# A change to a kernel

A Trainium2 kernel in raw Bass. Each change is traced through the code before it is run; then its result is given, and at the end why.

## The inputs

The reference program's inputs, by name, type and shape:

~~~text
L0_attn_x: float32 [2, 1024, 512]
L0_attn_W_in: float32 [512, 512]
L0_attn_W_out: float32 [512, 512]
L0_attn_log_A: float32 [32, 16]
L0_attn_W_dt: float32 [32, 512]
L0_attn_b_dt: float32 [32]
L0_ffn_w1: float32 [1365, 512]
L0_ffn_w3: float32 [1365, 512]
L0_ffn_w2: float32 [512, 1365]
L1_attn_q_kernel: float32 [16, 512, 128]
L1_attn_kv_kernel: float32 [2, 8, 512, 128]
L1_attn_out_kernel: float32 [16, 128, 512]
L1_attn_q_norm_scale: float32 [128]
L1_attn_k_norm_scale: float32 [128]
L1_ffn_router_weight: float32 [8, 512]
L1_ffn_gate_up_proj: float32 [8, 704, 512]
L1_ffn_down_proj: float32 [8, 512, 352]
L1_ffn_sh_gate_w: float32 [1408, 512]
L1_ffn_sh_up_w: float32 [1408, 512]
L1_ffn_sh_down_w: float32 [512, 1408]
L1_ffn_shared_gate_w: float32 [1, 512]
~~~

## The kernel

This version passes the check below. Parts that the changes do not touch are left out, as marked.

~~~python
from contextlib import ExitStack
import concourse.bass as bass
from concourse import mybir
F32 = mybir.dt.float32
F32R = mybir.dt.float32r
ALU = mybir.AluOpType
ACT = mybir.ActivationFunctionType
AX = mybir.AxisListType
P = 128
D = 512
KD = D // P
TOK = 2048
SEQ = 1024
BLK = 512
NB = TOK // BLK
TPB = BLK // P
NT = TOK // P
LN_EPS = 1e-5
class Sems:
    def __init__(self, nc, ctx, prefix):
        self.nc, self.prefix, self.made = nc, prefix, {}
        ctx.callback(self.clear)
# ... lines 23 to 26 left out
    def clear(self):
# ... lines 28 to 36 stand in the diff
        self.st, self.mv, self.ve, self.r, self.sh = sb("st", 6), sb("mv", 2), sb("ve", 1), sb("r", 1), sb("sh", 1)
        self.st2, self.mv2, self.ve2, self.r2 = sb("st2", 6), sb("mv2", 2), sb("ve2", 1), sb("r2", 1)
        self.nhalf = sb("nhalf", 1)
    def sem(self, n):
        return self.s(f"{self.name}_{n}")
    def yt(self, b, t):
        return self.y[:, TPB * b + t, :]
    def xb(self, b):
        return self.x[:, TPB * (b % self.slots):TPB * (b % self.slots) + TPB, :]
    def x_load(self, sp, b):
# ... lines 47 to 50 left out
        sp.dma_start(self.xb(b), self.x_src[BLK * b:BLK * (b + 1), :].rearrange("(t p) d -> p t d", p=P)) \
            .then_inc(self.sem(f"x_loaded{b % self.slots}"), 16)
    def x_store(self, sp, b):
# ... lines 54 to 137 stand in the diff
    return mm
HEADS = 32
FFN1_CHUNKS = 11
def recurrence_phase(nc, io, keep):
    xT_hi, xT_lo, y, ident = keep["xT_hi"], keep["xT_lo"], keep["y"], keep["ident"]
    with ExitStack() as ctx:
        s = Sems(nc, ctx, "rec")
        sb = lambda n, shape, dt=F32: ctx.enter_context(nc.sbuf_tensor("rec_" + n, shape, dt))
        ps = lambda n, shape: ctx.enter_context(nc.psum_tensor("rec_" + n, shape, F32))
# ... lines 147 to 158 left out
        x = sb("x", [P, TPB, D])
# ... lines 160 to 171 stand in the diff
            def x_in(b):
# ... lines 173 to 189 left out
            for b in range(NB):
                for _k in range(3 if b < NB - 1 else FFN1_CHUNKS - 9):
# ... lines 192 to 197 left out
                    sp.dma_start(absw[:, n % 2, 2, :], io["ffn_d"][n]).then_inc(s(f"absw{n % 2}"), 16)
                    n += 1
# ... lines 200 to 221 stand in the diff
                dve.wait_ge(s(f"x_in{b}"), 16)
                pre.x_stats(dve, b)
# ... lines 224 to 231 left out
            def scan(b, c):
                dve.wait_ge(s("xp"), KD * b + c + 1)
                dve.wait_ge(s("a"), KD * b + c + 1)
                if b % (SEQ // BLK) and c == 0:
                    dve.wait_ge(s("carry"), b)
                dve.tensor_tensor_scan(xp(b, c), a[:, c, :], xp(b, c),
                                       carry[:, c:c + 1] if b % (SEQ // BLK) else 0.0, ALU.mult, ALU.add) \
                    .then_inc(s("ys"), 1)
# ... lines 240 to 263 left out
                              wdt_hi[:, :, 0:HEADS].bitcast(F32), ALU.subtract).then_inc(s("wz_lo"), 1)
# ... lines 265 to 274 stand in the diff
                split_ys(b, (0, 1))
# ... lines 276 to 305 stand in the diff
            def abs_sums():
                n = chunk[0]
                if n == FFN1_CHUNKS:
                    return
                chunk[0] += 1
                act.wait_ge(s(f"absw{n % 2}"), 32 * (n // 2 + 1))
                for w in range(3):
                    act.activation(absw[:, n % 2, w, :], absw[:, n % 2, w, :], ACT.Abs,
                                   accum_out=keep["abs_sum"][:, w, n:n + 1]).then_inc(s("abs_sum"), 1)
# ... lines 315 to 348 left out
            def y_out(b, tiles):
                for t in tiles:
                    n = TPB * b + t
                    act.wait_ge(s("ps_out"), n + 1)
                    act.activation(y[:, n, :], ps_out[:, n % 2, :], ACT.Copy).then_inc(s("y_out"), 1)
# ... lines 354 to 379 left out
            for b in range(NB):
                for c in range(KD):
                    act.wait_ge(s("ys"), KD * b + c + 1)
                    if b >= 1 and c == 0:
                        act.wait_ge(s("ps_out"), TPB * b)
# ... lines 385 to 413 stand in the diff
                q = KD * b + c
                if c == 0:
                    pe.wait_ge(pre.sem("xT_lo"), TPB * (b + 1))
# ... lines 417 to 420 left out
                bb, cc = slice(BLK * b, BLK * (b + 1)), slice(P * c, P * (c + 1))
# ... lines 422 to 426 left out
                pe.wait_ge(pre.sem("xT_lo"), TPB * (b + 1))
# ... lines 428 to 443 left out
            def out_product(b, tiles):
                for t in tiles:
                    n = TPB * b + t
                    if t == 0:
                        pe.wait_ge(s("ys_lo"), KD * (b + 1))
                        pe.wait_ge(s("wout_lo"), 1)
                    if n >= 2:
                        pe.wait_ge(s("y_out"), n - 1)
                    tt = slice(P * t, P * (t + 1))
                    passes(pe, ps_out[:, n % 2, :], [(l[:, c, tt], r[:, c, :]) for c in range(KD) for l, r in
                                                     ((ys_hi, wout_hi), (ys_hi, wout_lo), (ys_lo, wout_hi))]) \
                        .then_inc(s("ps_out"), 1)
# ... lines 456 to 464 left out
            for c in range(KD):
                mm = pe.transpose(ps_dt[:, HEADS * c:HEADS * (c + 1)], lnexp[:, P * c:P * (c + 1)],
# ... lines 467 to 475 left out
            dt_product(1)
# ... lines 477 to 495 stand in the diff
GRAN = 32
CPG = 3
class Swiglu:
    def __init__(self, nc, ctx, s, name, io_gu, io_d, n_chunks, ternary, keep, x_src, x_dst, last_phase):
# ... lines 500 to 506 stand in the diff
        self.raw_gu, self.raw_d = sb("raw_gu", [P, CPG, 2 * D]), sb("raw_d", [P, CPG, D])
# ... lines 508 to 515 left out
        self.h_hi, self.h_lo = sb("h_hi", [P, CPG, BLK], F32R), sb("h_lo", [P, CPG, BLK], F32R)
# ... lines 517 to 526 stand in the diff
            with eng.Fori(1, self.groups - 1) as g:
                body(g, False, False)
        else:
            for g in range(1, self.groups - 1):
# ... lines 531 to 547 stand in the diff
            sp.wait_ge(self.s("h"), CPG * n - CPG)
        src = self.io_coef
# ... lines 550 to 554 left out
    def sp_program(self, sp):
# ... lines 556 to 565 stand in the diff
            for b in range(NB):
                if not self.ternary:
                    if b + 1 < NB:
                        self.load_coef(sp, g, b + 1)
# ... lines 570 to 602 stand in the diff
        dve.tensor_tensor(self.wd_lo[:, 0:size, :], self.raw_d[:, 0:size, :],
                          self.wd_hi[:, 0:size, :].bitcast(F32), ALU.subtract).then_inc(self.s("wd_split"), 1)
    def tern_op(self, dve, dst, src, w, tern_no, done):
        th, nth = self.scale[:, w:w + 1], self.scale[:, 3 + w:4 + w]
        tmp = self.tern[:, D * (tern_no % 2):D * (tern_no % 2) + D]
        dve.tensor_scalar(tmp, src, nth, -1.0, ALU.is_ge, ALU.add).then_inc(self.s("tern"), 1)
        dve.wait_ge(self.s("tern"), tern_no)
# ... lines 610 to 621 stand in the diff
    def gu_products(self, pe, g, b, c, first):
        s, q = self.s, self.qn(g, b, c)
# ... lines 624 to 630 stand in the diff
        for w, out, done in ((0, self.ps_g, "gate"), (1, self.ps_u, "up")):
# ... lines 632 to 637 left out
            passes(pe, out[:, slot, :], terms).then_inc(s(done), 1)
    def d_products(self, pe, g, b, size):
# ... lines 640 to 647 stand in the diff
                pe.wait_ge(s("acc"), m - 1)
            tt = slice(P * t, P * (t + 1))
            terms = []
            for c in range(size):
                terms += [(self.h_hi[:, c, tt], self.wd_hi[:, c, :]), (self.h_lo[:, c, tt], self.wd_hi[:, c, :])]
                if not self.ternary:
                    terms.append((self.h_hi[:, c, tt], self.wd_lo[:, c, :]))
            passes(pe, self.ps_d[:, t % 2, :], terms).then_inc(s("down"), 1)
# ... lines 656 to 662 stand in the diff
                    self.gu_products(pe, g, b, 1, first)
# ... lines 664 to 666 left out
                self.gu_products(pe, g, b, 0, first)
# ... lines 668 to 674 stand in the diff
                if last and not self.last_phase and b >= 2:
                    self.norm.turn(pe, b - 2, ident, (2, 3))
# ... lines 677 to 685 stand in the diff
        slot = q % 2 if isinstance(g, int) else (CPG * b + c) % 2
# ... lines 687 to 691 left out
    def split_hi(self, act, g, b, c, size):
        s, q, n = self.s, self.qn(g, b, c), NB * g + b
        slot = q % 2 if isinstance(g, int) else (CPG * b + c) % 2
        act.wait_ge(s("ps_read" if self.ternary else "h"), q + 1)
        if not (isinstance(n, int) and n < 1):
            act.wait_ge(s("down"), TPB * n)
        act.activation(self.h_hi[:, c, :], self.h[:, slot, :], ACT.Copy).then_inc(s("h_hi"), 1)
# ... lines 699 to 711 stand in the diff
                            nm.hi(act, b - 2, (0, 1))
# ... lines 713 to 721 left out
                    if b == NB - 1 and not last and not self.ternary:
# ... lines 723 to 734 stand in the diff
        dve.wait_ge(s("silu"), q + 1)
        dve.wait_ge(s("up"), q + 1)
# ... lines 737 to 744 left out
    def split_lo(self, dve, g, b, c):
        s, q = self.s, self.qn(g, b, c)
        slot = q % 2 if isinstance(g, int) else (CPG * b + c) % 2
# ... lines 748 to 756 stand in the diff
                dve.tensor_copy(yt, self.ps_d[:, t % 2, :]).then_inc(s("acc"), 1)
            else:
                dve.tensor_tensor(yt, self.ps_d[:, t % 2, :], yt, ALU.add).then_inc(s("acc"), 1)
# ... lines 760 to 772 stand in the diff
                            if last and norms and b >= 2:
# ... lines 774 to 779 left out
                        if last and norms and b >= 2:
                            nm.lo(dve, b - 2, (0, 1))
# ... lines 782 to 788 stand in the diff
                        if c == 1 and last and b >= 1:
# ... lines 790 to 792 left out
                        if c == size - 1 and last and norms and b >= 1:
# ... lines 794 to 829 stand in the diff
                        nm.y_rstd(pool, b - 1)
                    if not self.ternary:
# ... lines 832 to 836 left out
                        pool.tensor_tensor(self.h[:, slot, :], self.h[:, slot, :], self.coef[:, b % 2, c, :],
                                           ALU.mult).then_inc(s("h"), 1)
                if last and b >= 1:
                    nm.x_add(pool, b - 1)
# ... lines 841 to 850 stand in the diff
# ... lines 851 to 889 left out
def experts_phase(nc, io, keep):
    NL = 10
    with ExitStack() as ctx:
# ... lines 893 to 895 left out
        sb = lambda n, shape, dt=F32: ctx.enter_context(nc.sbuf_tensor("moe_" + n, shape, dt))
# ... lines 897 to 906 left out
        ident = keep["ident"]
# ... lines 908 to 1007 left out
KVH, GRP, HD = 8, 2, 128
BT = SEQ // P
WT = 3
# ... lines 1011 to 1014 left out
def attention_phase(nc, io, keep):
    with ExitStack() as ctx:
        s = Sems(nc, ctx, "att")
        sb = lambda n, shape, dt=F32: ctx.enter_context(nc.sbuf_tensor("att_" + n, shape, dt))
        ps = lambda n, shape: ctx.enter_context(nc.psum_tensor("att_" + n, shape, F32))
        xT_hi, xT_lo, y, ident = keep["xT_hi"], keep["xT_lo"], keep["y"], keep["ident"]
        raw_w, raw_o = sb("raw_w", [P, KD, D]), sb("raw_o", [P, GRP, D])
        w_hi, w_lo = sb("w_hi", [P, KD, D], F32R), sb("w_lo", [P, KD, D], F32R)
# ... lines 1023 to 1026 left out
        qkv = sb("qkv", [P, 2, D])
        sq = sb("sq", [P, 3 * HD])
        ss, ms, r = sb("ss", [P, 3]), sb("ms", [P, 3]), sb("r", [P, 4, 3])
        nhalf = sb("nhalf", [P, 3])
# ... lines 1031 to 1035 left out
        mx, nb_, sm, ri = sb("mx", [P, 2, GRP]), sb("nb", [P, 2, GRP]), sb("sm", [P, 2, GRP]), sb("ri", [P, 2, GRP])
# ... lines 1037 to 1046 stand in the diff
                for i in range(NT):
# ... lines 1048 to 1067 left out
        def _(sp):
# ... lines 1069 to 1088 left out
                load_o(k)
# ... lines 1090 to 1096 stand in the diff
            norm.const(pool)
            pool.memset(nhalf[:], -0.5).then_inc(s("nhalf"), 1)
            pool.memset(y[:], 0.0).then_inc(s("y_zero"), 1)
            pool.wait_ge(s("nhalf"), 1)
            def step(k, i, lagged):
# ... lines 1102 to 1119 left out
                for b, at in NORM_AT.items():
                    if isinstance(k, int) and (k, i) == at:
                        norm.y_rstd(pool, b)
# ... lines 1123 to 1131 stand in the diff
# ... lines 1132 to 1139 left out
            def step(k, i, lagged):
# ... lines 1141 to 1228 left out
                    dve.tensor_tensor(y[:, j, :], ps_o[:], y[:, j, :], ALU.add).then_inc(s("acc"), 1)
                for b, at in NORM_AT.items():
                    if isinstance(k, int) and (k, i) == at:
                        norm.y_stats(dve, b)
                        norm.y_shift(dve, b)
                        norm.x_stats(dve, b)
# ... lines 1235 to 1247 stand in the diff
                now = lagged(0)
# ... lines 1249 to 1272 left out
                if now:
                    _, n = now
# ... lines 1275 to 1281 stand in the diff
                pt = lagged(PT_LAG)
# ... lines 1283 to 1306 left out
                        norm.y_norm(act, b)
# ... lines 1308 to 1316 stand in the diff
                if i == 0:
# ... lines 1318 to 1324 stand in the diff
                if now and i:
                    project(k, i, now[1])
                tn = lagged(TURN_LAG)
                if tn:
# ... lines 1329 to 1331 left out
                    for h in range(3):
                        mm = pe.transpose(ps_t[:, P * h:P * (h + 1)], rot[:, j % 2, P * h:P * (h + 1)], ident[:])
# ... lines 1334 to 1384 left out
def build(nc, io):
    with ExitStack() as ctx:
        sb = lambda n, shape, dt=F32: ctx.enter_context(nc.sbuf_tensor(n, shape, dt))
        keep = {
            "ident": sb("ident", [P, P]),
            "xT_hi": sb("xT_hi", [P, KD, TOK], F32R),
            "xT_lo": sb("xT_lo", [P, KD, TOK], F32R),
            "y": sb("y", [P, NT, D]),
            "abs_sum": sb("abs_sum", [P, 3, FFN1_CHUNKS]),
# ... lines 1394 to 1414 left out
    up = np.concatenate([gu[:, I_MOE:].reshape(-1, D), f["L1_ffn_sh_up_w"]])
# ... lines 1416 to 1418 left out
    qkv = np.stack([np.concatenate([q[2 * k], q[2 * k + 1], kv[0, k], kv[1, k]], axis=1) for k in range(KVH)])
    qkv = qkv.reshape(KVH, KD, P, 4 * HD).transpose(0, 2, 1, 3)
# ... lines 1421 to 1444 left out
def kernel(**inputs):
# ... lines 1446 to 1451 left out
    io = {k: nc.dram_tensor("in_" + k, a.shape, F32, kind="ExternalInput").ap() for k, a in arrays.items()}
    io["x_mid"] = nc.dram_tensor("x_mid", (TOK, D), F32, kind="Internal").ap()
    io["coef"] = nc.dram_tensor("coef", (4 * MOE_CHUNKS, TOK), F32, kind="Internal").ap()
# ... lines 1455 to 1458 left out
~~~

## The check

Each version is built for the chip and then run in the instruction-level simulator with its race detector on. The run must end, and the outputs must be finite and agree with the reference within bounds. A version can fail by a data race, a semaphore race, a deadlock, NaN or inf, wrong values, a read of memory that it has not written, or a refusal by the build. The simulator fills memory that was never written with NaN and refuses most reads of bytes that still belong to an earlier tile.

## Change 1, to the kernel above

~~~diff
--- before.py
+++ after.py
@@ -28,9 +28,9 @@
         self.nc.clear_and_free_semaphores(list(self.made.values()))
         self.nc.all_engine_barrier()
 class BlockNorm:
-    def __init__(self, nc, ctx, name, sem, y, x, xT_hi, xT_lo, turned, x_src, x_dst, y_done):
+    def __init__(self, nc, ctx, name, sem, y, x, xT_hi, xT_lo, banks, x_src, x_dst, y_done):
         self.nc, self.s, self.name = nc, sem, name
-        self.y, self.x, self.xT_hi, self.xT_lo, self.turned = y, x, xT_hi, xT_lo, turned
+        self.y, self.x, self.xT_hi, self.xT_lo, self.banks = y, x, xT_hi, xT_lo, banks
         self.x_src, self.x_dst, self.y_done = x_src, x_dst, y_done
         self.slots = x.shape[1] // TPB if x is not None else 0
         sb = lambda n, w: ctx.enter_context(nc.sbuf_tensor(f"{name}_{n}", [P, TPB, w], F32))
@@ -54,84 +54,130 @@
         sp.wait_ge(self.sem("x_new"), TPB * (b + 1))
         sp.dma_start(self.x_dst[BLK * b:BLK * (b + 1), :].rearrange("(t p) d -> p t d", p=P), self.xb(b)) \
             .then_inc(self.sem(f"x_stored{b % self.slots}"), 16)
+    def x_store_tiles(self, sp, b):
+        for t in range(TPB):
+            n = TPB * b + t
+            sp.wait_ge(self.sem("x_new"), n + 1)
+            sp.dma_start(self.x_dst[P * n:P * (n + 1), :], self.xb(b)[:, t, :]).then_inc(self.sem("x_stored_tiles"), 16)
     def stores_done(self, sp):
         for k in range(self.slots):
-            sp.wait_ge(self.sem(f"x_stored{k}"), 16 * len(range(k, NB, self.slots)))
+            sp.wait_ge(self.sem(f"x_stored{k}"), 16 * len(range(k, NB - 1, self.slots)))
+        sp.wait_ge(self.sem("x_stored_tiles"), 16 * TPB)
     def const(self, pool):
         pool.memset(self.nhalf[:], -0.5).then_inc(self.sem("nhalf"), 1)
-    def _stats(self, dve, b, src, st, mv, ve, tag, ready=None):
-        for t in range(TPB):
-            if ready:
-                dve.wait_ge(self.sem(ready), TPB * b + t + 1)
+    def _stats(self, dve, b, src, st, mv, ve, tag, ready, tiles):
+        end = TPB * b + tiles[-1] + 1
+        for t in tiles:
+            ready(TPB * b + t)
             dve.bn_stats(st[:, t, :], src(t)).then_inc(self.sem(tag + "_part"), 1)
-        dve.wait_ge(self.sem(tag + "_part"), TPB * (b + 1))
-        for t in range(TPB):
+        dve.wait_ge(self.sem(tag + "_part"), end)
+        for t in tiles:
             dve.bn_aggr(mv[:, t, :], st[:, t, :]).then_inc(self.sem(tag + "_mv"), 1)
-        dve.wait_ge(self.sem(tag + "_mv"), TPB * (b + 1))
-        dve.tensor_scalar(ve[:], mv[:, :, 1:2], LN_EPS, None, ALU.add).then_inc(self.sem(tag + "_var"), 1)
-    def _rstd(self, pool, b, ve, r, tag):
+        dve.wait_ge(self.sem(tag + "_mv"), end)
+        ts = slice(tiles[0], tiles[-1] + 1)
+        dve.tensor_scalar(ve[:, ts, :], mv[:, ts, 1:2], LN_EPS, None, ALU.add) \
+            .then_inc(self.sem(tag + "_var"), len(tiles))
+    def _rstd(self, pool, b, ve, r, tag, tiles):
         if b == 0:
             pool.wait_ge(self.sem("nhalf"), 1)
-        pool.wait_ge(self.sem(tag + "_var"), b + 1)
-        pool.tensor_tensor(r[:], ve[:], self.nhalf[:], ALU.pow).then_inc(self.sem(tag + "_rstd"), 1)
-    def y_stats(self, dve, b):
-        self.y_done(dve, b)
-        self._stats(dve, b, lambda t: self.yt(b, t), self.st, self.mv, self.ve, "y")
-    def y_rstd(self, pool, b):
-        self._rstd(pool, b, self.ve, self.r, "y")
-    def y_shift(self, dve, b):
-        dve.wait_ge(self.sem("y_rstd"), b + 1)
-        dve.scalar_tensor_tensor(out=self.sh[:], in0=self.mv[:, :, 0:1], scalar=-1.0, in1=self.r[:],
-                                 op0=ALU.mult, op1=ALU.mult).then_inc(self.sem("y_shift"), 1)
-    def y_norm(self, act, b):
-        act.wait_ge(self.sem("y_shift"), b + 1)
-        for t in range(TPB):
+        pool.wait_ge(self.sem(tag + "_var"), TPB * b + tiles[-1] + 1)
+        ts = slice(tiles[0], tiles[-1] + 1)
+        pool.tensor_tensor(r[:, ts, :], ve[:, ts, :], self.nhalf[:, ts, :], ALU.pow) \
+            .then_inc(self.sem(tag + "_rstd"), len(tiles))
+    def y_stats(self, dve, b, tiles=range(TPB)):
+        self._stats(dve, b, lambda t: self.yt(b, t), self.st, self.mv, self.ve, "y",
+                    lambda n: self.y_done(dve, n), tiles)
+    def y_rstd(self, pool, b, tiles=range(TPB)):
+        self._rstd(pool, b, self.ve, self.r, "y", tiles)
+    def y_shift(self, dve, b, tiles=range(TPB)):
+        dve.wait_ge(self.sem("y_rstd"), TPB * b + tiles[-1] + 1)
+        ts = slice(tiles[0], tiles[-1] + 1)
+        dve.scalar_tensor_tensor(out=self.sh[:, ts, :], in0=self.mv[:, ts, 0:1], scalar=-1.0, in1=self.r[:, ts, :],
+                                 op0=ALU.mult, op1=ALU.mult).then_inc(self.sem("y_shift"), len(tiles))
+    def y_norm(self, act, b, tiles=range(TPB)):
+        act.wait_ge(self.sem("y_shift"), TPB * b + tiles[-1] + 1)
+        for t in tiles:
             act.activation(self.yt(b, t), self.yt(b, t), ACT.Identity, bias=self.sh[:, t, :],
                            scale=self.r[:, t, :]).then_inc(self.sem("y_normed"), 1)
-    def x_add(self, pool, b):
+    def x_add(self, pool, b, tiles=range(TPB)):
         pool.wait_ge(self.sem(f"x_loaded{b % self.slots}"), 16 * (b // self.slots + 1))
-        for t in range(TPB):
+        for t in tiles:
             pool.wait_ge(self.sem("y_normed"), TPB * b + t + 1)
             pool.tensor_tensor(self.xb(b)[:, t, :], self.xb(b)[:, t, :], self.yt(b, t), ALU.add) \
                 .then_inc(self.sem("x_new"), 1)
-    def x_stats(self, dve, b):
-        self._stats(dve, b, lambda t: self.xsrc(b, t), self.st2, self.mv2, self.ve2, "x",
-                    None if self.x is None else "x_new")
+    def x_stats(self, dve, b, tiles=range(TPB)):
+        def ready(n):
+            if self.x is not None:
+                dve.wait_ge(self.sem("x_new"), n + 1)
+        self._stats(dve, b, lambda t: self.xsrc(b, t), self.st2, self.mv2, self.ve2, "x", ready, tiles)
     def xsrc(self, b, t):
         return self.xb(b)[:, t, :] if self.x is not None else self.yt(b, t)
-    def x_rstd(self, pool, b):
-        self._rstd(pool, b, self.ve2, self.r2, "x")
-    def x_norm(self, dve, b):
-        dve.wait_ge(self.sem("x_rstd"), b + 1)
-        for t in range(TPB):
+    def x_rstd(self, pool, b, tiles=range(TPB)):
+        self._rstd(pool, b, self.ve2, self.r2, "x", tiles)
+    def x_norm(self, dve, b, tiles=range(TPB)):
+        dve.wait_ge(self.sem("x_rstd"), TPB * b + tiles[-1] + 1)
+        for t in tiles:
             dve.tensor_scalar(self.yt(b, t), self.xsrc(b, t), self.mv2[:, t, 0:1], self.r2[:, t, :],
                               ALU.subtract, ALU.mult).then_inc(self.sem("x_normed"), 1)
+    def bank(self, b, t):
+        banks = self.banks(b)
+        return banks[t % len(banks)]
     def turn(self, pe, b, ident, tiles=range(TPB)):
-        nbank = self.turned.shape[1]
         for t in tiles:
             n = TPB * b + t
             pe.wait_ge(self.sem("x_normed"), n + 1)
-            if n >= nbank:
-                pe.wait_ge(self.sem("xT_lo"), n - nbank + 1)
+            reuse = n - t if t < len(self.banks(b)) else n - len(self.banks(b)) + 1
+            if reuse:
+                pe.wait_ge(self.sem("xT_lo"), reuse)
             for c in range(KD):
-                mm = pe.transpose(self.turned[:, n % nbank, P * c:P * (c + 1)], self.yt(b, t)[:, P * c:P * (c + 1)],
-                                  ident[:])
+                mm = pe.transpose(self.bank(b, t)[:, P * c:P * (c + 1)], self.yt(b, t)[:, P * c:P * (c + 1)], ident[:])
             mm.then_inc(self.sem("turned"), 1)
-    def _turned(self, n):
-        return self.turned[:, n % self.turned.shape[1], :].rearrange("p (c t) -> p c t", c=KD)
+    def _turned(self, b, t):
+        return self.bank(b, t).rearrange("p (c t) -> p c t", c=KD)
     def hi(self, act, b, tiles=range(TPB)):
         for t in tiles:
             n = TPB * b + t
             act.wait_ge(self.sem("turned"), n + 1)
-            act.activation(self.xT_hi[:, :, P * n:P * (n + 1)], self._turned(n), ACT.Copy) \
+            act.activation(self.xT_hi[:, :, P * n:P * (n + 1)], self._turned(b, t), ACT.Copy) \
                 .then_inc(self.sem("xT_hi"), 1)
     def lo(self, dve, b, tiles=range(TPB)):
         for t in tiles:
             n = TPB * b + t
             dve.wait_ge(self.sem("xT_hi"), n + 1)
-            dve.tensor_tensor(self.xT_lo[:, :, P * n:P * (n + 1)], self._turned(n),
+            dve.tensor_tensor(self.xT_lo[:, :, P * n:P * (n + 1)], self._turned(b, t),
                               self.xT_hi[:, :, P * n:P * (n + 1)].bitcast(F32), ALU.subtract) \
                 .then_inc(self.sem("xT_lo"), 1)
+    def dve_tiles(self, dve, b, before=None):
+        norms = self.xT_hi is not None
+        for t in range(TPB + 2):
+            if t < TPB:
+                if before:
+                    before(t)
+                self.y_stats(dve, b, (t,))
+                self.y_shift(dve, b, (t,))
+            if norms and 1 <= t <= TPB:
+                self.x_stats(dve, b, (t - 1,))
+                self.x_norm(dve, b, (t - 1,))
+            if norms and t >= 2:
+                self.lo(dve, b, (t - 2,))
+    def pool_tiles(self, pool, b):
+        norms = self.xT_hi is not None
+        for t in range(TPB + 1):
+            if t < TPB:
+                self.y_rstd(pool, b, (t,))
+            if norms and t >= 1:
+                self.x_rstd(pool, b, (t - 1,))
+            if t < TPB:
+                self.x_add(pool, b, (t,))
+    def act_tiles(self, act, b, before=None):
+        norms = self.xT_hi is not None
+        for t in range(TPB + 2):
+            if t < TPB:
+                if before:
+                    before(t)
+                self.y_norm(act, b, (t,))
+            if norms and t >= 2:
+                self.hi(act, b, (t - 2,))
 def passes(pe, out, terms):
     for i, (lhsT, rhs) in enumerate(terms):
         mm = pe.matmul(out, lhsT, rhs, start=(i == 0), stop=(i == len(terms) - 1))
@@ -160,12 +206,14 @@
         absw = sb("absw", [P, 2, 3, BLK])
         raw_dt = absw[:, 0, 0, :].rearrange("p (c h) -> p c h", c=KD)
         ps_xp, ps_dt, ps_dtb = ps("ps_xp", [P, 2, BLK]), ps("ps_dt", [P, BLK]), ps("ps_dtb", [P, BLK])
-        ps_out, ps_t1, ps_t2 = ps("ps_out", [P, 2, D]), ps("ps_t1", [P, 1, D]), ps("ps_t2", [P, 1, D])
+        ps_out, ps_t = ps("ps_out", [P, 2, D]), ps("ps_t", [P, 2, D])
         def xp(b, c):
             return raw[:, b % 2, BLK * c:BLK * (c + 1)]
-        pre = BlockNorm(nc, ctx, "pre", s, y, None, xT_hi, xT_lo, ps_t1, None, None, None)
-        post = BlockNorm(nc, ctx, "post", s, y, x, xT_hi, xT_lo, ps_t2, io["x"], io["x_mid"],
-                         lambda dve, b: dve.wait_ge(s("y_out"), TPB * (b + 1)))
+        pre = BlockNorm(nc, ctx, "pre", s, y, None, xT_hi, xT_lo,
+                        lambda b: [ps_t[:, 0, :]] if b else [ps_t[:, 0, :], ps_t[:, 1, :]], None, None, None)
+        post = BlockNorm(nc, ctx, "post", s, y, x, xT_hi, xT_lo,
+                         lambda b: [ps_t[:, 1, :]] if b < NB - 1 else [ps_t[:, 0, :], ps_t[:, 1, :]],
+                         io["x"], io["x_mid"], lambda dve, n: dve.wait_ge(s("y_out"), n + 1))
         block = ctx.enter_context(nc.Block())
         @block.sync
         def _(sp):
@@ -200,22 +248,23 @@
                 if b >= 1:
                     post.x_store(sp, b - 1)
                     post.x_load(sp, b)
-            post.x_store(sp, NB - 1)
+            post.x_store_tiles(sp, NB - 1)
             post.stores_done(sp)
         @block.gpsimd
         def _(pool):
             pre.const(pool)
             post.const(pool)
-            pre.x_rstd(pool, 0)
-            pre.x_rstd(pool, 1)
-            for b in range(NB + 1):
+            for b in range(3):
+                pre.x_rstd(pool, b)
+            for b in range(NB):
                 if b >= 1:
                     post.y_rstd(pool, b - 1)
-                if b + 2 < NB:
-                    pre.x_rstd(pool, b + 2)
+                if b + 3 < NB:
+                    pre.x_rstd(pool, b + 3)
                 if b >= 1:
                     post.x_add(pool, b - 1)
                     post.x_rstd(pool, b - 1)
+            post.pool_tiles(pool, NB - 1)
         @block.vector
         def _(dve):
             def pre_stats(b):
@@ -265,10 +314,12 @@
             weight_lo("wout", raw[:, 1, :], wout_hi[:].rearrange("p c e -> p (c e)"), wout_lo[:].rearrange("p c e -> p (c e)"))
             softplus(0)
             pre.lo(dve, 1)
+            pre_stats(2)
             for c in range(KD):
                 scan(0, c)
             keep_state(0)
             softplus(1)
+            pre.x_norm(dve, 2)
             for b in range(NB):
                 if b >= 1:
                     post.y_stats(dve, b - 1)
@@ -276,30 +327,33 @@
                 if b >= 1:
                     post.y_shift(dve, b - 1)
                 split_ys(b, (2, 3))
-                if b + 2 < NB:
-                    pre_stats(b + 2)
-                    pre.x_norm(dve, b + 2)
+                if b >= 2:
+                    post.lo(dve, b - 2, (3,))
+                if b + 3 < NB:
+                    pre_stats(b + 3)
+                    pre.x_norm(dve, b + 3)
                 if b + 1 < NB:
-                    scan(b + 1, 0)
-                    scan(b + 1, 1)
+                    for t in (0, 1):
+                        if b + 2 < NB:
+                            pre.lo(dve, b + 2, (t,))
+                        scan(b + 1, t)
                 if b >= 1:
                     post.x_stats(dve, b - 1)
                 if b + 1 < NB:
-                    scan(b + 1, 2)
-                    scan(b + 1, 3)
+                    for t in (2, 3):
+                        if b + 2 < NB:
+                            pre.lo(dve, b + 2, (t,))
+                        scan(b + 1, t)
                     keep_state(b + 1)
                 if b >= 1:
                     post.x_norm(dve, b - 1)
+                    post.lo(dve, b - 1, (0, 1))
                 if b + 2 < NB:
-                    pre.lo(dve, b + 2)
                     softplus(b + 2)
                 if b >= 1:
-                    post.lo(dve, b - 1)
-            post.y_stats(dve, NB - 1)
-            post.y_shift(dve, NB - 1)
-            post.x_stats(dve, NB - 1)
-            post.x_norm(dve, NB - 1)
-            post.lo(dve, NB - 1)
+                    post.lo(dve, b - 1, (2,))
+            post.lo(dve, NB - 2, (3,))
+            post.dve_tiles(dve, NB - 1)
         @block.scalar
         def _(act):
             chunk = [0]
@@ -385,29 +439,46 @@
                     act.activation(ys_hi[:, c, :], xp(b, c), ACT.Copy).then_inc(s("ys_hi"), 1)
                 if b + 1 < NB:
                     xp_out(b + 1, 0)
+                if b >= 2:
+                    post.hi(act, b - 2, (3,))
                 if b >= 1:
                     post.y_norm(act, b - 1)
                 if b + 1 < NB:
+                    if b + 2 < NB:
+                        pre.hi(act, b + 2, (0,))
                     xp_out(b + 1, 1)
                     for c in range(KD):
                         decays(b + 1, c)
                         if c + 2 < KD:
+                            if b + 2 < NB:
+                                pre.hi(act, b + 2, (c + 1,))
                             xp_out(b + 1, c + 2)
+                    if b + 2 < NB:
+                        pre.hi(act, b + 2, (3,))
                     abs_sums()
-                if b + 2 < NB:
-                    pre.hi(act, b + 2)
-                y_out(b, (0,))
                 abs_sums()
-                y_out(b, (1,))
+                if b == NB - 1:
+                    abs_sums()
+                    break
+                y_out(b, (0, 1))
+                if b >= 1:
+                    post.hi(act, b - 1, (0,))
                 abs_sums()
                 y_out(b, (2,))
+                if b >= 1:
+                    post.hi(act, b - 1, (1,))
                 if b + 2 < NB:
                     softplus(b + 2)
                 y_out(b, (3,))
                 if b >= 1:
-                    post.hi(act, b - 1)
-            post.y_norm(act, NB - 1)
-            post.hi(act, NB - 1)
+                    post.hi(act, b - 1, (2,))
+            y_out(NB - 1, (0, 1))
+            post.hi(act, NB - 2, (0,))
+            y_out(NB - 1, (2,))
+            post.hi(act, NB - 2, (1, 2))
+            y_out(NB - 1, (3,))
+            post.hi(act, NB - 2, (3,))
+            post.act_tiles(act, NB - 1)
         @block.tensor
         def _(pe):
             def xp_product(b, c):
@@ -477,19 +548,32 @@
             for b in range(NB):
                 if b + 1 < NB:
                     xp_product(b + 1, 0)
+                if b >= 2:
+                    post.turn(pe, b - 2, ident, (3,))
+                if b + 1 < NB:
+                    if b + 2 < NB:
+                        pre.turn(pe, b + 2, ident, (0,))
                     xp_product(b + 1, 1)
                     for c in range(KD):
                         dt_spread(b + 1, c)
                         if c + 2 < KD:
+                            if b + 2 < NB:
+                                pre.turn(pe, b + 2, ident, (c + 1,))
                             xp_product(b + 1, c + 2)
-                if b + 2 < NB:
-                    pre.turn(pe, b + 2, ident)
-                out_product(b, (0, 1, 2))
+                    if b + 2 < NB:
+                        pre.turn(pe, b + 2, ident, (3,))
+                out_product(b, (0, 1))
+                if b >= 1:
+                    post.turn(pe, b - 1, ident, (0,))
+                out_product(b, (2,))
+                if b >= 1:
+                    post.turn(pe, b - 1, ident, (1,))
                 if b + 2 < NB:
                     dt_product(b + 2)
                 out_product(b, (3,))
                 if b >= 1:
-                    post.turn(pe, b - 1, ident)
+                    post.turn(pe, b - 1, ident, (2,))
+            post.turn(pe, NB - 2, ident, (3,))
             post.turn(pe, NB - 1, ident)
 MOE_CHUNKS = 33
 EXPERTS, I_MOE, I_SHARED = 8, 352, 1408
@@ -500,7 +584,7 @@
         self.nc, self.s, self.ternary, self.keep = nc, s, ternary, keep
         self.io_gu, self.io_d = io_gu, io_d
         self.groups = -(-n_chunks // CPG)
-        self.last_size = n_chunks - CPG * (self.groups - 1)
+        self.first_size = n_chunks - CPG * (self.groups - 1)
         self.last_phase = last_phase
         sb = lambda n, shape, dt=F32: ctx.enter_context(nc.sbuf_tensor(f"{name}_{n}", shape, dt))
         ps = lambda n, shape: ctx.enter_context(nc.psum_tensor(f"{name}_{n}", shape, F32))
@@ -517,10 +601,15 @@
         x = sb("x", [P, (1 if ternary else 1) * TPB, D])
         self.ps_g, self.ps_u, self.ps_d = ps("ps_g", [P, 2, BLK]), ps("ps_u", [P, 2, BLK]), ps("ps_d", [P, 2, D])
         self.ps_t = ps("ps_t", [P, 2, D])
-        self.norm = BlockNorm(nc, ctx, name + "_n", s, keep["y"], x, None if last_phase else keep["xT_hi"], keep["xT_lo"], self.ps_t,
-                              x_src, x_dst, lambda dve, b: dve.wait_ge(s("acc"), TPB * (4 * (self.groups - 1) + b + 1)))
+        self.norm = BlockNorm(nc, ctx, name + "_n", s, keep["y"], x, None if last_phase else keep["xT_hi"], keep["xT_lo"],
+                              lambda b: [self.ps_t[:, 0, :], self.ps_t[:, 1, :]], x_src, x_dst,
+                              lambda dve, n: dve.wait_ge(s("acc"), NT * (self.groups - 1) + n + 1))
     def size(self, g):
-        return self.last_size if isinstance(g, int) and g == self.groups - 1 else CPG
+        return self.first_size if isinstance(g, int) and g == 0 else CPG
+    def start(self, g):
+        if isinstance(g, int) and g == 0:
+            return 0
+        return CPG * g if self.first_size == CPG else CPG * g - (CPG - self.first_size)
     def peel(self, eng, body):
         body(0, True, False)
         if self.groups > 4:
@@ -531,17 +620,18 @@
                 body(g, False, False)
         body(self.groups - 1, False, True)
     def qn(self, g, b, c):
-        return 12 * g + (self.size(g) * b if isinstance(g, int) else CPG * b) + c
+        return NB * self.start(g) + self.size(g) * b + c
+    def loads(self, g, c):
+        return 16 * (g + 1) if c < self.first_size else 16 * g
     def load_gu(self, sp, g, c):
-        if not (isinstance(g, int) and g == 0):
-            sp.wait_ge(self.s("w_split"), CPG * g - CPG + c + 1)
-        k = CPG * g + c
-        sp.dma_start(self.raw_gu[:, c, :], self.io_gu[k]).then_inc(self.s(f"raw_gu{c}"), 16)
+        if not (isinstance(g, int) and (g == 0 or g == 1 and c >= self.first_size)):
+            sp.wait_ge(self.s("w_split"), self.start(g - 1) + c + 1)
+        sp.dma_start(self.raw_gu[:, c, :], self.io_gu[self.start(g) + c]).then_inc(self.s(f"raw_gu{c}"), 16)
     def load_d(self, sp, g):
         if not (isinstance(g, int) and g == 0):
             sp.wait_ge(self.s("wd_split"), g)
         for c in range(self.size(g)):
-            sp.dma_start(self.raw_d[:, c, :], self.io_d[CPG * g + c]).then_inc(self.s("raw_d"), 16)
+            sp.dma_start(self.raw_d[:, c, :], self.io_d[self.start(g) + c]).then_inc(self.s("raw_d"), 16)
     def load_coef(self, sp, g, b):
         n = NB * g + b
         if not (isinstance(n, int) and n < 2):
@@ -556,10 +646,8 @@
         nm = self.norm
         def body(g, first, last):
             more = not last
-            nxt_last = isinstance(g, int) and g + 1 == self.groups - 1
-            n_next = self.last_size if nxt_last else CPG
             if more:
-                for c in range(n_next):
+                for c in range(CPG):
                     self.load_gu(sp, g + 1, c)
             if last:
                 nm.x_load(sp, 0)
@@ -570,33 +658,29 @@
                     elif more:
                         self.load_coef(sp, g + 1, 0)
                 if b == 0 and more:
-                    self.load_d_sized(sp, g + 1, n_next)
+                    self.load_d(sp, g + 1)
                 if last and b >= 1:
                     nm.x_store(sp, b - 1)
                     nm.x_load(sp, b)
             if last:
-                nm.x_store(sp, NB - 1)
+                nm.x_store_tiles(sp, NB - 1)
                 nm.stores_done(sp)
         if not self.ternary:
             self.load_coef(sp, 0, 0)
         self.peel(sp, body)
-    def load_d_sized(self, sp, g, size):
-        sp.wait_ge(self.s("wd_split"), g)
-        for c in range(size):
-            sp.dma_start(self.raw_d[:, c, :], self.io_d[CPG * g + c]).then_inc(self.s("raw_d"), 16)
     def first_loads(self, sp):
-        for c in range(CPG):
+        for c in range(self.first_size):
             self.load_gu(sp, 0, c)
         self.load_d(sp, 0)
     def w_hi(self, act, g, c):
-        act.wait_ge(self.s(f"raw_gu{c}"), 16 * (g + 1))
+        act.wait_ge(self.s(f"raw_gu{c}"), self.loads(g, c))
         act.activation(self.wgu_hi[:, c, :], self.raw_gu[:, c, :], ACT.Copy).then_inc(self.s("w_hi"), 1)
     def w_lo(self, dve, g, c):
-        dve.wait_ge(self.s("w_hi"), CPG * g + c + 1)
+        dve.wait_ge(self.s("w_hi"), self.start(g) + c + 1)
         dve.tensor_tensor(self.wgu_lo[:, c, :], self.raw_gu[:, c, :], self.wgu_hi[:, c, :].bitcast(F32),
                           ALU.subtract).then_inc(self.s("w_split"), 1)
     def wd_hi_(self, act, g, size):
-        act.wait_ge(self.s("raw_d"), 16 * CPG * (g + 1))
+        act.wait_ge(self.s("raw_d"), 16 * (self.start(g) + size))
         act.activation(self.wd_hi[:, 0:size, :], self.raw_d[:, 0:size, :], ACT.Copy).then_inc(self.s("wd_hi"), 1)
     def wd_lo_(self, dve, g, size):
         dve.wait_ge(self.s("wd_hi"), g + 1)
@@ -610,12 +694,12 @@
         op = dve.scalar_tensor_tensor(out=dst, in0=src, scalar=th, in1=tmp, op0=ALU.is_gt, op1=ALU.add)
         op.then_inc(self.s(done), 1)
     def tern_gu(self, dve, g, c, base):
-        dve.wait_ge(self.s(f"raw_gu{c}"), 16 * (g + 1))
+        dve.wait_ge(self.s(f"raw_gu{c}"), self.loads(g, c))
         for w in range(2):
             self.tern_op(dve, self.wgu_hi[:, c, D * w:D * (w + 1)], self.raw_gu[:, c, D * w:D * (w + 1)], w,
                          base + w + 1, "w_split" if w else "w_half")
     def tern_d(self, dve, g, size, base):
-        dve.wait_ge(self.s("raw_d"), 16 * (CPG * g + size))
+        dve.wait_ge(self.s("raw_d"), 16 * (self.start(g) + size))
         for c in range(size):
             self.tern_op(dve, self.wd_hi[:, c, :], self.raw_d[:, c, :], 2, base + c + 1,
                          "wd_split" if c == size - 1 else "w_half")
@@ -624,7 +708,7 @@
         slot = q % 2 if isinstance(g, int) else (CPG * b + c) % 2
         hi, lo = self.keep["xT_hi"], self.keep["xT_lo"]
         if b == 0:
-            pe.wait_ge(s("w_split"), CPG * g + c + 1)
+            pe.wait_ge(s("w_split"), self.start(g) + c + 1)
         if not (isinstance(q, int) and q < 2):
             pe.wait_ge(s("ps_read"), q - 1)
         bb = slice(BLK * b, BLK * (b + 1))
@@ -640,8 +724,7 @@
         s, n = self.s, NB * g + b
         if b == 0:
             pe.wait_ge(s("wd_split"), g + 1)
-        qq = self.qn(g, b, size) if isinstance(g, int) else CPG * n + CPG
-        pe.wait_ge(s("h_lo"), qq)
+        pe.wait_ge(s("h_lo"), self.qn(g, b, size))
         for t in range(TPB):
             m = TPB * n + t
             if not (isinstance(m, int) and m < 2):
@@ -656,7 +739,7 @@
     def pe_program(self, pe):
         ident = self.keep["ident"]
         def body(g, first, last):
-            size = self.size(g) if last else CPG
+            size = self.size(g)
             for b in range(NB):
                 if first and b == 0 and not self.ternary:
                     self.gu_products(pe, g, b, 0, first)
@@ -668,7 +751,7 @@
                 if b:
                     self.d_products(pe, g, b - 1, size)
                 elif not first:
-                    self.d_products(pe, g - 1, NB - 1, CPG)
+                    self.d_products(pe, g - 1, NB - 1, self.size(g - 1))
                 if last and not self.last_phase and b >= 2:
                     self.norm.turn(pe, b - 2, ident, (0, 1))
                 self.gu_products(pe, g, b, 1, first)
@@ -677,9 +760,11 @@
                 if size > 2:
                     self.gu_products(pe, g, b, 2, first)
         self.peel(pe, body)
-        self.d_products(pe, self.groups - 1, NB - 1, self.last_size)
         if not self.last_phase:
-            self.norm.turn(pe, NB - 2, ident)
+            self.norm.turn(pe, NB - 2, ident, (0, 1))
+        self.d_products(pe, self.groups - 1, NB - 1, CPG)
+        if not self.last_phase:
+            self.norm.turn(pe, NB - 2, ident, (2, 3))
             self.norm.turn(pe, NB - 1, ident)
     def silu(self, act, g, b, c):
         s, q = self.s, self.qn(g, b, c)
@@ -699,13 +784,13 @@
     def act_program(self, act):
         nm = self.norm
         def body(g, first, last):
-            size = self.size(g) if last else CPG
+            size = self.size(g)
             for b in range(NB):
                 for c in range(size):
                     if c == 0 and b:
                         self.split_hi(act, g, b - 1, size - 1, size)
                     elif c == 0 and not first:
-                        self.split_hi(act, g - 1, NB - 1, CPG - 1, CPG)
+                        self.split_hi(act, g - 1, NB - 1, self.size(g - 1) - 1, CPG)
                     self.silu(act, g, b, c)
                     if c == 0:
                         if last and not self.last_phase and b >= 2:
@@ -723,12 +808,13 @@
                         act.wait_ge(self.s("up"), self.qn(g, b, c) + 1)
                         self.w_hi(act, g + 1, c)
         self.peel(act, body)
-        self.split_hi(act, self.groups - 1, NB - 1, self.last_size - 1, self.last_size)
+        self.split_hi(act, self.groups - 1, NB - 1, CPG - 1, CPG)
+        def before(t):
+            if t == 2:
+                nm.hi(act, NB - 2, (2, 3))
         if not self.last_phase:
-            nm.hi(act, NB - 2)
-        nm.y_norm(act, NB - 1)
-        if not self.last_phase:
-            nm.hi(act, NB - 1)
+            nm.hi(act, NB - 2, (0, 1))
+        nm.act_tiles(act, NB - 1, None if self.last_phase else before)
     def times_up(self, dve, g, b, c):
         s, q = self.s, self.qn(g, b, c)
         slot = q % 2 if isinstance(g, int) else (CPG * b + c) % 2
@@ -748,9 +834,9 @@
         dve.wait_ge(s("h_hi"), q + 1)
         dve.tensor_tensor(self.h_lo[:, c, :], self.h[:, slot, :], self.h_hi[:, c, :].bitcast(F32), ALU.subtract) \
             .then_inc(s("h_lo"), 1)
-    def add_up(self, dve, g, b, first):
+    def add_up(self, dve, g, b, first, tiles=range(TPB)):
         s, n = self.s, NB * g + b
-        for t in range(TPB):
+        for t in tiles:
             dve.wait_ge(s("down"), TPB * n + t + 1)
             yt = self.keep["y"][:, TPB * b + t, :]
             if first:
@@ -760,13 +846,13 @@
     def dve_program(self, dve):
         nm, norms = self.norm, not self.last_phase
         def body(g, first, last):
-            size = self.size(g) if last else CPG
+            size = self.size(g)
             for b in range(NB):
                 for c in range(size):
                     if c == 0 and b:
                         self.split_lo(dve, g, b - 1, size - 1)
                     elif c == 0 and not first:
-                        self.split_lo(dve, g - 1, NB - 1, CPG - 1)
+                        self.split_lo(dve, g - 1, NB - 1, self.size(g - 1) - 1)
                     self.times_up(dve, g, b, c)
                     if c == 0:
                         if b:
@@ -782,7 +868,7 @@
                     else:
                         if c == 1 and b == 0 and not first:
                             if self.ternary:
-                                self.tern_d(dve, g, size, 9 * g + 2 * size)
+                                self.tern_d(dve, g, size, 3 * self.start(g) + 2 * size)
                             else:
                                 self.wd_lo_(dve, g, size)
                         self.split_lo(dve, g, b, c - 1)
@@ -794,36 +880,33 @@
                             nm.x_stats(dve, b - 1)
                     if b == NB - 1 and not last:
                         if self.ternary:
-                            nsz = self.last_size if isinstance(g, int) and g + 1 == self.groups - 1 else CPG
-                            if c < nsz:
-                                self.tern_gu(dve, g + 1, c, 9 * g + 9 + 2 * c)
+                            for cc in range(c, CPG if c == size - 1 else c + 1):
+                                dve.wait_ge(self.s("up"), self.qn(g, b, min(cc, size - 1)) + 1)
+                                self.tern_gu(dve, g + 1, cc, 3 * self.start(g + 1) + 2 * cc)
                         else:
                             self.w_lo(dve, g + 1, c)
         if self.ternary:
-            for c in range(CPG):
+            for c in range(self.first_size):
                 self.tern_gu(dve, 0, c, 2 * c)
-            self.tern_d(dve, 0, CPG, 2 * CPG)
+            self.tern_d(dve, 0, self.first_size, 2 * self.first_size)
         dve.wait_ge(self.s("y_zero"), 1)
         self.peel(dve, body)
         b, g = NB - 1, self.groups - 1
-        self.split_lo(dve, g, b, self.last_size - 1)
+        self.split_lo(dve, g, b, CPG - 1)
         if norms:
             nm.x_norm(dve, b - 1)
-        self.add_up(dve, g, b, False)
-        if norms:
-            nm.lo(dve, b - 1)
-        nm.y_stats(dve, b)
-        nm.y_shift(dve, b)
-        if norms:
-            nm.x_stats(dve, b)
-            nm.x_norm(dve, b)
-            nm.lo(dve, b)
+            nm.lo(dve, b - 1, (0, 1))
+        def before(t):
+            self.add_up(dve, g, b, False, (t,))
+            if norms and t == 2:
+                nm.lo(dve, b - 1, (2, 3))
+        nm.dve_tiles(dve, b, before)
     def pool_program(self, pool):
         nm, s = self.norm, self.s
         nm.const(pool)
         pool.memset(self.keep["y"][:, TPB * (NB - 1):TPB * NB, :], 0.0).then_inc(s("y_zero"), 1)
         def body(g, first, last):
-            size = self.size(g) if last else CPG
+            size = self.size(g)
             for b in range(NB):
                 for c in range(size):
                     if last and b >= 1 and c == 1:
@@ -841,10 +924,7 @@
                     if not self.last_phase:
                         nm.x_rstd(pool, b - 1)
         self.peel(pool, body)
-        nm.y_rstd(pool, NB - 1)
-        nm.x_add(pool, NB - 1)
-        if not self.last_phase:
-            nm.x_rstd(pool, NB - 1)
+        nm.pool_tiles(pool, NB - 1)
 FFN1_HIDDEN = 1365
 def ternary_phase(nc, io, keep):
     with ExitStack() as ctx:
@@ -1037,10 +1117,11 @@
         pT_hi, pT_lo = sb("pT_hi", [P, WT, GRP, P], F32R), sb("pT_lo", [P, WT, GRP, P], F32R)
         e_hi, e_lo = sb("e_hi", [P, 2, GRP, P], F32R), sb("e_lo", [P, 2, GRP, P], F32R)
         x = sb("x", [P, TPB, D])
-        ps_x, ps_t, ps_s = ps("ps_x", [P, 1, D]), ps("ps_t", [P, D]), ps("ps_s", [P, GRP, 512])
+        ps_xt, ps_s = ps("ps_xt", [P, 2, D]), ps("ps_s", [P, GRP, 512])
+        ps_x, ps_t = ps_xt[:, 0, :], ps_xt[:, 1, :]
         ps_pt, ps_e, ps_o = ps("ps_pt", [P, WT + 1, GRP, P]), ps("ps_e", [P, D]), ps("ps_o", [P, D])
-        norm = BlockNorm(nc, ctx, "n", s, y, x, xT_hi, xT_lo, ps_x, io["x_mid"], io["x_mid"],
-                         lambda dve, b: dve.wait_ge(s("acc"), NT * (KVH - 1) + TPB * (b + 1)))
+        norm = BlockNorm(nc, ctx, "n", s, y, x, xT_hi, xT_lo, lambda b: [ps_xt[:, 0, :], ps_xt[:, 1, :]],
+                         io["x_mid"], io["x_mid"], lambda dve, n: dve.wait_ge(s("acc"), NT * (KVH - 1) + n + 1))
         NORM_AT = {b: divmod(NT * (KVH - 1) + TPB * b + TPB - 1 + OUT_LAG + 1, NT) for b in range(NB - 1)}
         def heads(eng, step):
             def body(k, first):
@@ -1090,7 +1171,9 @@
             for b in range(NB):
                 if b:
                     norm.x_load(sp, b)
-                norm.x_store(sp, b)
+                if b < NB - 1:
+                    norm.x_store(sp, b)
+            norm.x_store_tiles(sp, NB - 1)
             norm.stores_done(sp)
         @block.gpsimd
         def _(pool):
@@ -1123,9 +1206,7 @@
                         norm.x_add(pool, b)
                         norm.x_rstd(pool, b)
             heads(pool, step)
-            norm.y_rstd(pool, NB - 1)
-            norm.x_add(pool, NB - 1)
-            norm.x_rstd(pool, NB - 1)
+            norm.pool_tiles(pool, NB - 1)
         @block.vector
         def _(dve):
             dve.wait_ge(s("tables"), 16 * 11)
@@ -1235,13 +1316,9 @@
                         norm.x_norm(dve, b)
             heads(dve, step)
             norm.lo(dve, 0)
-            norm.y_stats(dve, NB - 1)
-            norm.y_shift(dve, NB - 1)
             norm.lo(dve, 1)
-            norm.x_stats(dve, NB - 1)
             norm.lo(dve, 2)
-            norm.x_norm(dve, NB - 1)
-            norm.lo(dve, NB - 1)
+            norm.dve_tiles(dve, NB - 1)
         @block.scalar
         def _(act):
             def step(k, i, lagged):
@@ -1275,7 +1352,7 @@
                     act.wait_ge(s("proj"), n + 1)
                     wait(act, "rot", n - 1)
                     wait(act, "v_lo", n - 1)
-                    act.activation(qkv[:, i % 2, :], ps_x[:, 0, :], ACT.Copy).then_inc(s("qkv"), 1)
+                    act.activation(qkv[:, i % 2, :], ps_x, ACT.Copy).then_inc(s("qkv"), 1)
                     act.wait_ge(s("qkv"), n + 1)
                     wait(act, "ss", n)
                     act.activation(sq[:], qkv[:, i % 2, 0:3 * HD], ACT.Square).then_inc(s("sq"), 1)
@@ -1308,9 +1385,8 @@
             heads(act, step)
             norm.hi(act, 0)
             norm.hi(act, 1)
-            norm.y_norm(act, NB - 1)
             norm.hi(act, 2)
-            norm.hi(act, NB - 1)
+            norm.act_tiles(act, NB - 1)
         @block.tensor
         def _(pe):
             def project(k, i, n):
@@ -1318,7 +1394,7 @@
                     pe.wait_ge(s("w_lo"), KD * k + KD)
                 wait(pe, "qkv", n)
                 tt = slice(P * i, P * (i + 1))
-                passes(pe, ps_x[:, 0, :], [(l[:, c, tt], r_[:, c, :]) for c in range(KD) for l, r_ in
+                passes(pe, ps_x, [(l[:, c, tt], r_[:, c, :]) for c in range(KD) for l, r_ in
                                            ((xT_hi, w_hi), (xT_hi, w_lo), (xT_lo, w_hi))]).then_inc(s("proj"), 1)
             def step(k, i, lagged):
                 now = lagged(0)
~~~

### Trace

1. Hunks in order.
- `BlockNorm`: `turned` becomes the bank list `banks(b)`. Statistics, rstd, shift and norm take `tiles`. The `_var`, `_rstd` and `y_shift` counts go per tile. `x_store_tiles`, `dve_tiles`, `pool_tiles` and `act_tiles` are new.
- Recurrence: `ps_t1` and `ps_t2` become `ps_t` (2 banks), and turns, `hi`, `lo` and `y_out` are interleaved.
- `Swiglu`: the short group moves from last to first (`first_size`, `start`, `loads`, `qn`), and the tails go per tile.
- Attention: `ps_x` and `ps_t` become slices of `ps_xt`, both given to the norm. The tails go per tile.

2. Semaphore counts in `BlockNorm`. `ve` now increments by `len(tiles)` and the pool waits for `TPB * b + tiles[-1] + 1`. A whole block b=1 raises 4 to 8 and waits 8. For b=3 tile 0, 12 goes to 13 and the wait is 13. `_rstd` and `y_shift` agree. Is an engine increment of 4 legal? The Trainium skill's overview says that compute semaphores increment by 1, and nothing printed shows a larger compute increment passing. No printed builder line refuses it, so some risk stays open.

3. `stores_done`: with one slot, `range(0, 3, 1)` gives 48, which is blocks 0 to 2. The four tile stores total 64, and the only wait on `x_stored_tiles` is for the full 64, so a partial completion cannot meet it.

4. `turn` reuse. With two banks, tile 12 waits `xT_lo` 12, tile 13 also 12, and tile 14 waits 13 (tile 12 split). With one bank, n=4 waits 4 and n=5 waits 5. Each bank is therefore drained before it is rewritten.

5. Bank crossing in the recurrence. `pre` block 0 uses bank 1 and `post` block 0 tile 0 has `reuse` 0. Could it overwrite unread data? `pe.wait_ge(pre.sem("xT_lo"), TPB * (b + 1))` in the products has already waited for 4. `post` block 3 takes bank 0, last used by `pre` block 3; the products of block 3 waited for `pre` 16. Closed. PSUM totals 2+1+1+2+2 = 8 banks.

6. Recurrence order at b=0.
- PE: xp(1,0), turn(2,0), xp(1,1), spread 0, turn(2,1), xp(1,2), spread 1, turn(2,2).
- ACT: xp_out(1,0), hi(2,0), xp_out(1,1), decays 0, hi(2,1).
- DVE: stats and norm of 3, lo(2,0), scan(1,0), lo(2,1), scan(1,1).

turn(2,1) needs lo(2,0), which precedes scan(1,0). turn(2,2) needs lo(2,1), which follows scan(1,0), and that needs decays 0, issued before hi(2,1). No cycle. `x_norm(2)` needs pool `x_rstd(2)`, now issued before the loop; block 3 is issued at pool b=0.

7. Middle trip b=1 and the carry to b=2. PE out(1,0..1), post turn(0,0), out(1,2), turn(0,1), dt(3), out(1,3), turn(0,2). DVE does x_norm(0), lo(0,0..1), softplus(3), lo(0,2). ACT softplus(3) follows hi(0,1), and DVE lo(0,0) precedes its softplus. Tile 3 is turned after xp(3,0), its hi follows xp_out(3,0), and its lo follows split_ys(2,3). Each side has that tile at the matching point.

8. Last trip. ACT does `abs_sums()` twice and breaks: 3+3+3+2 = 11 = `FFN1_CHUNKS`, matching SP's 3,3,3,2. Then hi(2,(1,2)) waits for turn(2,2), which follows out(3,3). That product waits `y_out` n-1 = 14, and ACT has issued 15 by then. No cycle.

9. Per-tile tails. Pool: y_rstd0, x_add0, y_rstd1, x_rstd0, x_add1. DVE: y_stats0, y_shift0, y_stats1, y_shift1, x_stats0, x_norm0. y_shift1 needs y_rstd1, behind x_add0, which needs ACT y_norm0, which needs y_shift0. x_norm0 needs x_rstd0, after y_rstd1. At t=2, lo0 needs hi0, which ACT issues after y_norm2, already enabled by y_shift2. Could `sh` tile 0 be rewritten while ACT still reads block 2, when `norms` is false? The pool's `x_add(2)` waits `y_normed` 12 before y_rstd(3), on which y_shift(3) waits. Closed.

10. `Swiglu` tail. PE: turn(2,(0,1)), d_products, turn(2,(2,3)), turn(3). d_products tile 3 waits for `acc` of tile 1, added by DVE at t=1. DVE lo(2,(2,3)) at t=2 needs ACT hi at t=2, before y_norm2, and y_norm1 needs only y_shift1. It runs through.

11. Group arithmetic. 11 chunks give 4 groups with first size 2; start is 0, 2, 5, 8. `qn`: group 0 covers 0 to 7, group 1 begins at 8, group 3 at 32 and ends at 43. `raw_gu2` is first loaded at g=1, and `loads(1,2)` is 16. `load_gu(2,2)` waits `w_split` 5 = 2+3. `raw_d` waits 32, 80, 128, 176. Ternary numbers: group 0 uses 1 to 6, and `3 * start(1)` is 6. At c=1 of group 0, cc runs over 1 and 2, each behind an `up` wait; `wgu` slot 2 has no earlier reader. 33 chunks give 11 groups of 3, so a `Fori` value g takes `CPG * g`, as in the old formula.

12. Hidden parts of that body. The ternary phase with `norms` now has three chunks in its last group, so `c == size - 1` moves to 2. `x_stats` then needs pool `x_add`, which follows y_rstd at c=1 and ACT's y_norm. ACT's printed last trips hold no wait on `x_stats`. The exact y_norm line is left out.

13. Attention banks. `ps_xt[:, 1, :]` serves both the head transposes and the norm, and block 0 tile 1 has no reuse wait. The heads' last score products consume the copies taken from `ps_t`, after those transposes; the exact wait and the `turn` calls are left out. `ps_x` is read into `qkv`, and the last head turn reads `rot`, derived from it. Nothing printed shows a conflict. DVE and ACT both do blocks 0, 1, 2 and then tiles, so their orders agree.

14. Forecast: counts, banks and orders agree wherever printed. The riskiest new access is `post` using `ps_t` bank 1 (and bank 0 at the end) after `pre`, closed by the products' wait on `pre.sem("xT_lo")`. The residual doubts are the increment by `len(tiles)` and the unseen lines in attention and in the three-chunk last group. A pass is expected.

Verdict before the run: it passes the check (chance of passing: 75 in 100).

### Result

The version passed the check.

## Why change 1 passed

A near version read memory that it had not written, or went out of bounds:

~~~text
RuntimeError: Attempt to read data for sbuf tensor abs_sum (id: 10) accessed memory that's partially uninitialized
~~~

From that version to this one:

~~~diff
--- before.py
+++ after.py
@@ -459,4 +459,5 @@
                 abs_sums()
                 if b == NB - 1:
+                    abs_sums()
                     break
                 y_out(b, (0, 1))
~~~

The easiest place to break was the absolute-sum count in the scalar engine's rewritten recurrence loop. `keep["abs_sum"]` has `FFN1_CHUNKS` = 11 columns, and each `abs_sums()` call fills column `n` for `w` 0 to 2. The old loop called it three times in trips 0 to 2 and twice in the last: 11.

The new loop leaves early at `b == NB - 1`. Trips 0 to 2 still call it three times: under `if b + 1 < NB`, unconditionally, and after `y_out(b, (0, 1))`. The last trip reaches only the unconditional call, so the `abs_sums()` before `break` supplies the second: 9 + 2 = 11. The sync queue likewise runs `range(3 if b < NB - 1 else FFN1_CHUNKS - 9)`: 3+3+3+2.

The near version lacks that one call. It stops at 10 columns, so column 10 is never written, which fits the message that `abs_sum` is "partially uninitialized". The message names the tensor, not the reader; the reader's lines are left out. The deciding rule is the check's, that memory must be written before it is read, with the counts taken from the code. The simulator pass settles nothing about the chip.

The trace in hindsight. The deciding step is 8: "3+3+3+2 = 11 = `FFN1_CHUNKS`" recounts correctly and is the count that the near version breaks. Step 14 names the shared `ps_t` banks as the riskiest access instead, so the count's weight was not seen.

Steps 12 and 13 rest partly on left-out lines (the y_norm placement, the attention turns and copies). The result shows that those paths ran clean in the simulator, and that the build and simulator accept the increment by `len(tiles)` doubted in step 2; on a chip that is not run.

To carry over. When a loop that does side work is given an early `break`, recount the side calls per trip, the last one included, against the number of chunks loaded and columns to be written.
